# A change to a kernel

A Trainium2 kernel in raw Bass. Each change is traced through the code before it is run; then its result is given, and at the end why.

## The inputs

From the reference program:

~~~python
kernel_name = 'mk_prb_d1_jaxref_r8_7be27f'
_drawn_inputs = setup_inputs
def setup_inputs(seed: int=0):
    np.random.seed(seed)
    _w = jnp.asarray
    def _L0_attn_setup():
        import jax, jax.numpy as jnp
        import numpy as np
        N, L, D_IN, H, HD, D_OUT = (4, 256, 128, 16, 64, 128)
        DIM = H * HD
        key = jax.random.key(seed)
        ks = jax.random.split(key, 5)
        s_in = 1.0 / np.sqrt(D_IN)
        s_d = 1.0 / np.sqrt(DIM)
        return {'data': jax.random.normal(ks[0], (N, L, D_IN), jnp.float32), 'W_qkv': jax.random.uniform(ks[1], (D_IN, 3 * DIM), jnp.float32, -s_in, s_in), 'b_qkv': jax.random.uniform(ks[2], (3 * DIM,), jnp.float32, -s_in, s_in), 'W_out': jax.random.uniform(ks[3], (DIM, D_OUT), jnp.float32, -s_d, s_d), 'b_out': jax.random.uniform(ks[4], (D_OUT,), jnp.float32, -s_d, s_d)}
    _L0_attn_in = _L0_attn_setup()
    def _L0_ffn_setup():
        import jax, jax.numpy as jnp
        import numpy as np
        from jax import lax
        T, B, I, M, O = (32, 64, 128, 128, 128)
        def _xavier(key, shape):
            fan_out, fan_in = shape
            limit = float(np.sqrt(6.0 / (fan_in + fan_out)))
            return jax.random.uniform(key, shape, jnp.float32, -limit, limit)
        key = jax.random.key(seed)
        ks = jax.random.split(key, 9)
        x = jax.random.normal(ks[0], (T, B, I), jnp.float32)
        return {'x': x, 'wf': _xavier(ks[1], (M, I)), 'uf': _xavier(ks[2], (M, M)), 'bf': jnp.zeros((M,), jnp.float32), 'wi': _xavier(ks[3], (M, I)), 'ui': _xavier(ks[4], (M, M)), 'bi': jnp.zeros((M,), jnp.float32), 'wc': _xavier(ks[5], (M, I)), 'uc': _xavier(ks[6], (M, M)), 'bc': jnp.zeros((M,), jnp.float32), 'wo': _xavier(ks[7], (O, I)), 'uo': _xavier(ks[8], (O, M)), 'bo': jnp.zeros((O,), jnp.float32), 'in_c': jnp.zeros((M,), jnp.float32)}
    _L0_ffn_in = _L0_ffn_setup()
    _d = {'L0_attn_data': _L0_attn_in['data'], 'L0_attn_W_qkv': _L0_attn_in['W_qkv'], 'L0_attn_b_qkv': _L0_attn_in['b_qkv'], 'L0_attn_W_out': _L0_attn_in['W_out'], 'L0_attn_b_out': _L0_attn_in['b_out'], 'L0_ffn_wf': _L0_ffn_in['wf'], 'L0_ffn_uf': _L0_ffn_in['uf'], 'L0_ffn_bf': _L0_ffn_in['bf'], 'L0_ffn_wi': _L0_ffn_in['wi'], 'L0_ffn_ui': _L0_ffn_in['ui'], 'L0_ffn_bi': _L0_ffn_in['bi'], 'L0_ffn_wc': _L0_ffn_in['wc'], 'L0_ffn_uc': _L0_ffn_in['uc'], 'L0_ffn_bc': _L0_ffn_in['bc'], 'L0_ffn_wo': _L0_ffn_in['wo'], 'L0_ffn_uo': _L0_ffn_in['uo'], 'L0_ffn_bo': _L0_ffn_in['bo'], 'L0_ffn_in_c': _L0_ffn_in['in_c']}
    _x0 = _d['L0_attn_data']
    _d['L0_attn_data'] = jax.random.normal(jax.random.fold_in(jax.random.key(seed), 1), (8, 512, 128), dtype=_x0.dtype)
    del _x0
    return _d
def setup_inputs(seed=0):
    import zlib
    import numpy as np
    out = dict(_drawn_inputs(seed))
    spreads = {'L0_ffn_bf': (0.0, 0.736),
     'L0_ffn_bi': (0.0, 0.698),
     'L0_ffn_bc': (0.0, 0.1),
     'L0_ffn_bo': (0.0, 0.1),
     'L0_ffn_in_c': (0.0, 0.8)}
    factors = {'L0_attn_W_qkv': 3.775, 'L0_attn_b_out': 3.666}
    for name, (base, spread) in spreads.items():
        noise = np.random.default_rng([zlib.crc32(name.encode()), seed]).standard_normal(out[name].shape)
        drawn = base * np.exp(spread * noise) if base else spread * noise
        out[name] = jnp.asarray(drawn.astype(out[name].dtype))
    for name, factor in factors.items():
        out[name] = (out[name] * factor).astype(out[name].dtype)
    return out
~~~

## The kernel

This version passes the check below. Parts that the changes do not touch are left out, as marked.

~~~python
import concourse.bass as bass
from concourse import mybir
from contextlib import ExitStack
def build_block(nc, data, W_qkv, b_qkv, W_out, b_out, wf, uf, bf, wi, ui, bi, wc, uc, bc, wo, uo, bo, in_c, out):
    f32 = mybir.dt.float32
    f32r = mybir.dt.float32r
    ALU = mybir.AluOpType
    ACT = mybir.ActivationFunctionType
    AX = mybir.AxisListType
    P = 128
    N, L, D = data.shape
    DIM = W_qkv.shape[1] // 3
    PAIRS = DIM // P
    HD = P // 2
    TB = L // P
# ... lines 16 to 18 left out
    STRETCHES = PAIRS // 2
    BIASES = 3 * PAIRS + 6
    B_V, B_OUT, B_F, B_I, B_C, B_O, IN_C = 2 * PAIRS, 3 * PAIRS, 25, 26, 27, 28, 29
# ... lines 22 to 27 left out
    with ctx:
# ... lines 29 to 34 left out
        bcol = sb("bcol", [P, 32])
        bhalf = sb("bhalf", [P, 2])
        bfin = sb("bfin", [P, 1])
        probs = sb("probs", [P, 2, 2, TB, L])
        XH = sb("XH", [P, N, L], f32r)
        XL = sb("XL", [P, N, L], f32r)
        WH = sb("WH", [P, 3 * DIM], f32r)
        WL = sb("WL", [P, 3 * DIM], f32r)
        WO = sb("WO", [P, PAIRS, D])
        VALL = sb("VALL", [P, TB, DIM])
        XSH = sb("XSH", [P, L], f32r)
        XSL = sb("XSL", [P, L], f32r)
# ... lines 47 to 59 left out
        AT = sb("AT", [P, PAIRS, L])
        OT = sb("OT", [P, L])
        TG = sb("TG", [P, L])
        RES = sb("RES", [P, TB, D])
# ... lines 64 to 68 left out
        TM = sb("TM", [4 * TB, P])
        epst = sb("epst", [P, 1])
        spare = sb("spare", [P, 2])
        stats = sb("stats", [P, N, TB, 6])
        std = sb("std", [P, N, TB])
        mv = sb("mv", [P, N, TB, 2])
        rstd = sb("rstd", [P, N, TB])
        x_all = AT[:, :, :].rearrange("p n (b d) -> p n b d", d=D)
        W_raw = probs[:, 0, :, :, :].rearrange("p a b l -> p (a b l)")[:, 0:3 * DIM]
        w_raw = probs[:, 1, 0, 0:2, :].rearrange("p b (w i) -> p (b w) i", w=4)
        brow = probs[0:32, 1, 0, 2, 0:P]
        gw_half = [probs[:, 1, 1, k, :].rearrange("p (w m) -> p w m", m=P) for k in range(2)]
        state, tf, tg = OT[:, :], RES[:, :, :].rearrange("p b d -> p (b d)"), TG[:, :]
        st = ctx.enter_context(nc.psum_tensor("st", [P, 2, 2, L], f32))
# ... lines 83 to 89 stand in the diff
        value_banks = [pv[:, :], misc[:, :]]
        GATES = (0, 2, 1)
        gate_banks = [pv[:, :], mx[:, 1, :], misc[:, :]]
        x_bank = mx[:, 0, :]
        w_banks = [pv[:, :], misc[:, :]]
        passed_sp = sem("passed_sp")
        ld_x0 = sem("ld_x0")
        ld_b, ld_w, ld_wo = sem("ld_b"), sem("ld_w"), sem("ld_wo")
        ld_x = [sem("ld_x12"), sem("ld_x34"), sem("ld_x57")]
        ld_W = [sem("ld_Wq"), sem("ld_Wk"), sem("ld_Wv")]
        id0, id1, ones_set, pads_set, pads_nm, eps_set = sem("id0"), sem("id1"), sem("ones_set"), sem("pads_set"), sem("pads_nm"), sem("eps_set")
        bias_tr, bias_col, bias_half, bias_fold, bias_fin = (sem("bias_tr"), sem("bias_col"), sem("bias_half"),
                                                             sem("bias_fold"), sem("bias_fin"))
        gw_tr, gw_raw, gw_hi, gw_lo = sem("gw_tr"), sem("gw_raw"), sem("gw_hi"), sem("gw_lo")
# ... lines 104 to 112 left out
        q_done, k_done, v_done, den_done, o_done, tr_done = (
            sem("q_done"), sem("k_done"), sem("v_done"), sem("den_done"), sem("o_done"), sem("tr_done"))
        st_done, mx_done, pv_done = sem("st_done"), sem("mx_done"), sem("pv_done")
        v_evac, q_hi, k_hi, exp_done, pv_evac, o_evac = (
            sem("v_evac"), sem("q_hi"), sem("k_hi"), sem("exp_done"),
            sem("pv_evac"), sem("o_evac"))
        q_lo, k_lo, red_done, max_turned, tm_done, den_used, r16_done, rd_done, out_done = (
            sem("q_lo"), sem("k_lo"), sem("red_done"), sem("max_turned"), sem("tm_done"), sem("den_used"), sem("r16_done"),
            sem("rd_done"), sem("out_done"))
# ... lines 122 to 130 left out
        def unnormalised(first, s):
            return AT[:, s % PAIRS, :] if first or s % PAIRS >= 2 else PV2[:, s % PAIRS, :]
        def placed(n, j):
            return (STRETCHES * n + j + 1) * 32
        def batches(eng, step):
            step(0, True, False)
            with eng.Fori(1, N - 1) as n:
                step(n, False, False)
            step(N - 1, False, True)
        block = ctx.enter_context(nc.Block())
        @block.sync
        def _(sp):
# ... lines 143 to 149 left out
            sp.dma_start(WO[:, :, :], Wo_v).then_inc(ld_wo, 16)
            sp.dma_start(x_all[:, 3:5, :, :], data_t[:, 3:5, :, :]).then_inc(ld_x[1], 16)
            sp.dma_start(x_all[:, 5:N, :, :], data_t[:, 5:N, :, :]).then_inc(ld_x[2], 16)
            def stage_x(n):
                sp.wait_ge(xl_done, n + 1 if isinstance(n, int) else N)
                sp.dma_start(XSH[:, :].bitcast(f32), XH[:, n, :].bitcast(f32)).then_inc(d_xs, 16)
                sp.dma_start(XSL[:, :].bitcast(f32), XL[:, n, :].bitcast(f32)).then_inc(d_xs, 16)
# ... lines 157 to 163 left out
            def place_max(n, j):
                sp.wait_ge(tm_done, STRETCHES * n + j + 1)
                sp.sem_inc(passed_sp, 1)
                for h in range(2):
                    sp.dma_start(MROW[AUX[h], :, :].bitcast(f32).rearrange("p a (b j) -> p (a b) j", j=P),
                                 TM[2 * TB * h:2 * TB * h + 2 * TB, :]).then_inc(d_m, 16)
            def place_first(a, copied, landed):
                sp.wait_ge(copied, 1)
                for h in range(2):
                    sp.dma_start(MROW[AUX[h], a, :].bitcast(f32).rearrange("p (b j) -> p b j", j=P),
                                 TM[2 * TB * h + TB * a:2 * TB * h + TB * (a + 1), :]).then_inc(landed, 16)
# ... lines 175 to 178 left out
            def step(n, first, last):
                for j in range(STRETCHES):
                    if not first:
                        spread_divisors(n, j)
                    if j == 0 and not first:
                        sp.wait_ge(state_lo, N + 1)
                        sp.dma_start(RES[:, :, :], data_t[:, n - 1, :, :]).then_inc(d_res, 16)
                    if j == 1 and not last:
                        sp.wait_ge(v_done, 8 * n + 8)
                        sp.wait_ge(q_done, 8 * n + 8)
# ... lines 189 to 201 left out
            sp.dma_start(RES[:, :, :], data_t[:, N - 1, :, :]).then_inc(d_res, 16)
            sp.wait_ge(out_done, N)
            sp.dma_start(out_t[:, N - 1, :, :], RES[:, :, :]).then_inc(out_rows, 16)
            sp.wait_ge(out_rows, 16 * N)
        @block.gpsimd
        def _(pool):
# ... lines 208 to 224 left out
            def standardise(n):
                pool.wait_ge(rstd_done, 2 if n < 3 else 3)
                for b in range(TB):
                    nc.gpsimd.tensor_scalar(x_all[:, n, b, :], x_all[:, n, b, :], mv[:, n, b, 0:1], rstd[:, n, b:b + 1],
                                            ALU.subtract, ALU.mult).then_inc(xn_done, 1)
            def lo_gates(k):
                pool.wait_ge(gw_raw, k + 1)
                pool.wait_ge(gw_hi, k + 1)
# ... lines 233 to 239 left out
            def normalise(n, t, s, first=False):
                pool.wait_ge(rd_done, t + 1)
                pool.wait_ge(pv_evac, t + 1)
                if not first and s % PAIRS == 0:
                    pool.wait_ge(o_done, n)
                nc.gpsimd.tensor_tensor(AT[:, s % PAIRS, :], unnormalised(first, s), RD[:, s % 2, :],
                                        ALU.mult).then_inc(norm_done, 1)
            def first_sum(n, j, t, s, first):
# ... lines 248 to 253 left out
                nc.gpsimd.tensor_tensor(PSUMK[:, s % 2, :, :], e[:, :, 0, :], e[:, :, 1, :], ALU.add).then_inc(sum_part, 1)
            def second_sum(t, s):
                pool.wait_ge(exp_done, 4 * t + 3)
                pool.wait_ge(sum_part, 2 * t + 1)
                nc.gpsimd.tensor_tensor(PSUMK[:, s % 2, :, :], PSUMK[:, s % 2, :, :], probs[:, s % 2, :, 2, :],
                                        ALU.add).then_inc(sum_part, 1)
            def third_sum(t, s):
                pool.wait_ge(exp_done, 4 * t + 4)
                pool.wait_ge(sum_part, 2 * t + 2)
                nc.gpsimd.tensor_tensor(PSUMK[:, s % 2, :, :], PSUMK[:, s % 2, :, :], probs[:, s % 2, :, 3, :],
                                        ALU.add).then_inc(sum_done, 1)
            def step(n, first, last):
                for j in range(STRETCHES):
# ... lines 267 to 269 left out
                    for k in range(2):
# ... lines 271 to 273 left out
                        if first and s + k + 2 < N:
# ... lines 275 to 280 left out
                    elif not first:
# ... lines 282 to 285 left out
        def _(act):
            act.dma_start(brow[0:3 * PAIRS, :], b_qkv.rearrange("(c r) -> c r", r=P)).then_inc(ld_b, 16)
            for i, v in enumerate((b_out, bf, bi, bc, bo, in_c)):
                act.dma_start(brow[B_OUT + i:B_OUT + i + 1, :], v.rearrange("(a r) -> a r", a=1)).then_inc(ld_b, 16)
            act.wait_ge(eps_set, 1)
            nc.scalar.activation(spare[:, 0:1], epst[:, :], ACT.Sqrt)
            def deviation(n0, n1):
                act.wait_ge(bn_done, TB * n1)
                nc.scalar.activation(std[:, n0:n1, :], mv[:, n0:n1, :, 1], ACT.Sqrt, bias=epst[:, :]).then_inc(std_done, 1)
            def hi_x(n):
                act.wait_ge(xt_done, n + 1)
                nc.scalar.copy(XH[:, n, :], x_bank).then_inc(xh_done, 1)
# ... lines 298 to 300 left out
            def tanh_gate(s, k):
                g = GATES[k]
                act.wait_ge(gate_done, 3 * s + k + 1)
                nc.scalar.activation(tg if g == 2 else gate_banks[k], gate_banks[k], ACT.Tanh,
                                     bias=bcol[:, B_C:B_C + 1] if g == 2 else bhalf[:, g:g + 1],
                                     scale=1.0 if g == 2 else 0.5).then_inc(t_done, 1)
            def hi_state(step, source=misc[:, :]):
                act.wait_ge(state_done, step + 1)
                nc.scalar.copy(DH[:, :], source).then_inc(state_hi, 1)
            def keep_state(s):
                act.wait_ge(state_done, s + 2)
                nc.scalar.copy(state, misc[:, :]).then_inc(state_kept, 1)
            def tanh_h(n):
                act.wait_ge(h_done, n + 1)
                nc.scalar.activation(OT[:, :], misc[:, :], ACT.Tanh, bias=bcol[:, B_O:B_O + 1]).then_inc(ht_done, 1)
            def hi_q(t, s, source):
                act.wait_ge(q_done, t + 1)
                wait(act, st_done, 4 * t - 12)
                nc.scalar.activation(QH[:, s % 4, :], source, ACT.Identity,
                                     bias=bcol[:, s % PAIRS:s % PAIRS + 1]).then_inc(q_hi, 1)
            def hi_k(t, s, source):
                act.wait_ge(k_done, t + 1)
                wait(act, st_done, 4 * t - 12)
                nc.scalar.activation(KH[:, s % 4, :], source, ACT.Identity,
                                     bias=bcol[:, PAIRS + s % PAIRS:PAIRS + s % PAIRS + 1]).then_inc(k_hi, 1)
            def evac_v(projected, half, tb, source):
                act.wait_ge(v_done, projected)
                nc.scalar.copy(VALL[:, tb, half * L:(half + 1) * L], source).then_inc(v_evac, 1)
            def evac_pv(n, t, s):
                act.wait_ge(pv_done, t + 1)
                start = isinstance(n, int) and n == 0
                if start:
                    act.wait_ge(xt_done, s % PAIRS + 1)
                elif s in (0, 1):
                    act.wait_ge(norm_done, t - 7)
                elif s == 2:
# ... lines 337 to 345 left out
            def hi_gates(k):
                act.wait_ge(gw_tr, k + 1)
                nc.scalar.mul(gw_half[k], w_banks[k].rearrange("p (w m) -> p w m", m=P),
                              0.5 if k else 1.0).then_inc(gw_raw, 1)
                nc.scalar.mul(gwH[:, 4 * k:4 * k + 4, :], w_banks[k].rearrange("p (w m) -> p w m", m=P),
                              0.5 if k else 1.0).then_inc(gw_hi, 1)
            deviation(0, 1)
            hi_weights(0)
            hi_x(0)
            act.wait_ge(bias_tr, 1)
            nc.scalar.copy(bcol[:, 0:BIASES], misc[:, 0:BIASES]).then_inc(bias_col, 1)
            hi_weights(1)
            hi_state(0, state)
            hi_q(0, 0, first_q[0])
            hi_k(0, 0, first_k[0])
            hi_weights(2)
            hi_q(1, 1, first_q[1])
            hi_k(1, 1, first_k[1])
# ... lines 364 to 374 stand in the diff
            def evac_values(t, j):
                for k in range(2):
                    evac_v(6 + t, 1 if j < 2 else 0, 2 * (j % 2) + k, value_banks[k])
            def recur(s):
                tanh_gate(s, 0)
                if s + 1 < N:
                    hi_x(s + 1)
                tanh_gate(s, 1)
                tanh_gate(s, 2)
            def step(n, first, last):
                for j in range(STRETCHES):
                    s, t = 2 * j, 8 * n + 2 * j
                    ahead = not (last and j >= 2)
                    if not (first and j == 0):
                        evac_pv(n, t - 1, s - 1)
                    exps(t, s, 0)
                    exps(t, s, 1)
                    if first and j == 0:
                        hi_q(2, 2, first_q[2])
                        hi_k(2, 2, first_k[2])
                    exps(t, s, 2)
                    if first and j > 0:
                        evac_values(t, j)
                    exps(t, s, 3)
# ... lines 399 to 404 stand in the diff
                        recur(s)
                    for u in range(TB):
                        exps(t + 1, s + 1, u)
                    if first:
                        keep_state(s)
                        hi_state(s + 1)
                    if ahead:
                        if not first:
                            evac_values(t, j)
                        for k in range(2):
                            hi_q(t + 4 + k, s + 4 + k, q_banks[k])
# ... lines 416 to 422 stand in the diff
                    if first:
                        keep_state(s + 1)
                        hi_state(s + 2)
                    evac_pv(n, t, s)
                    if first and j == 0:
                        deviation(3, N)
            batches(act, step)
# ... lines 430 to 442 stand in the diff
            def standardise(n):
                dve.wait_ge(rstd_done, 1)
                for b in range(TB):
                    nc.vector.tensor_scalar(x_all[:, n, b, :], x_all[:, n, b, :], mv[:, n, b, 0:1], rstd[:, n, b:b + 1],
                                            ALU.subtract, ALU.mult).then_inc(xn_done, 1)
            def lo_weights(i):
                dve.wait_ge(wh_done, i + 1)
                nc.vector.tensor_tensor(WL[:, i * DIM:(i + 1) * DIM], W_raw[:, i * DIM:(i + 1) * DIM],
                                        WH[:, i * DIM:(i + 1) * DIM], ALU.subtract).then_inc(wl_done[i], 1)
            def lo_x(n):
                dve.wait_ge(xh_done, n + 1)
                nc.vector.tensor_tensor(XL[:, n, :], x_bank, XH[:, n, :], ALU.subtract).then_inc(xl_done, 1)
            def lo_state(step, source=misc[:, :]):
                dve.wait_ge(state_hi, step + 1)
                nc.vector.tensor_tensor(DL[:, :], source, DH[:, :], ALU.subtract).then_inc(state_lo, 1)
            def forget(s):
                dve.wait_ge(t_done, 3 * s + 1)
                wait(dve, state_kept, s)
                nc.vector.scalar_tensor_tensor(tf, gate_banks[0], 1.0, state, ALU.add, ALU.mult).then_inc(ab_done, 1)
            def admit(s):
                dve.wait_ge(t_done, 3 * s + 3)
                nc.vector.scalar_tensor_tensor(misc[:, :], misc[:, :], 1.0, tg, ALU.add, ALU.mult).then_inc(ab_done, 1)
            def update(s):
                dve.wait_ge(ab_done, 2 * s + 2)
                nc.vector.scalar_tensor_tensor(misc[:, :], tf, 0.5, misc[:, :], ALU.mult, ALU.add).then_inc(state_done, 1)
            def lo_k(t, s, source):
                dve.wait_ge(k_hi, t + 1)
                nc.vector.scalar_tensor_tensor(KL[:, s % 4, :], source,
                                               bcol[:, PAIRS + s % PAIRS:PAIRS + s % PAIRS + 1],
                                               KH[:, s % 4, :], ALU.add, ALU.subtract).then_inc(k_lo, 1)
            def lo_q(t, s, source):
                dve.wait_ge(q_hi, t + 1)
                nc.vector.scalar_tensor_tensor(QL[:, s % 4, :], source, bcol[:, s % PAIRS:s % PAIRS + 1],
                                               QH[:, s % 4, :], ALU.add, ALU.subtract).then_inc(q_lo, 1)
            def maxima(t, s, b, turned=0):
                wait(dve, max_turned, turned)
                dve.wait_ge(mx_done, 4 * t + b + 1)
                nc.vector.tensor_reduce(NM[:, 0:4 * TB].rearrange("p (h a b) -> p h a b", h=2, a=2)[:, :, s % 2, b],
                                        mx[:, :, :], AX.X, ALU.max, negate=True).then_inc(red_done, 1)
            def take_max(count):
                dve.wait_ge(max_turned, count + 1)
                wait(dve, d_m, 32 * count)
                nc.vector.tensor_copy(TM[:, :], mx[0:4 * TB, 0, 0:P]).then_inc(tm_done, 1)
# ... lines 486 to 505 left out
            def join(n, last=False):
                dve.wait_ge(o_done, n + 1)
                dve.wait_ge(ht_done, n + 1)
                nc.vector.scalar_tensor_tensor(OT[:, :], (mx[:, 0, :] if last else mx[:, 1, :]), bfin[:, :], OT[:, :], ALU.add,
                                               ALU.add).then_inc(o_evac, 1)
            def finish(n):
                dve.wait_ge(tr_done, n + 1)
                dve.wait_ge(d_res, 16 * n + 16)
                nc.vector.tensor_tensor(RES[:, :, :], misc[:, :].rearrange("p (b d) -> p b d", d=D), RES[:, :, :],
                                        ALU.add).then_inc(out_done, 1)
            moments(0)
            invert(0, 0, 1)
            standardise(0)
            lo_x(0)
            lo_weights(1)
            dve.wait_ge(bias_col, 1)
            nc.vector.tensor_scalar(bhalf[:, :], bcol[:, B_F:B_F + 2], 0.5, None, ALU.mult).then_inc(bias_half, 1)
            nc.vector.tensor_scalar(state, bcol[:, IN_C:IN_C + 1].to_broadcast([P, L]), 2.0, None,
                                    ALU.mult).then_inc(state_done, 1)
            moments(1)
            moments(2)
            maxima(0, 0, 0)
            lo_q(0, 0, first_q[0])
            maxima(0, 0, 1)
            lo_k(0, 0, first_k[0])
# ... lines 531 to 553 stand in the diff
                    ahead = not (last and j >= 2)
                    coming = not (last and j == 3)
                    if first and j == 0:
                        maxima(2, 2, 0, 1)
                        lo_q(3, 3, first_q[3])
                        maxima(2, 2, 1)
                        lo_k(3, 3, first_k[3])
                    elif coming:
                        maxima(t + 2, s + 2, 0, STRETCHES * n + j + 1)
                        for b in range(1, TB):
                            maxima(t + 2, s + 2, b)
                    if first:
# ... lines 566 to 578 stand in the diff
                        lo_state(s + 1)
                    if coming:
                        maxima(t + 3, s + 3, 3)
                    if ahead:
# ... lines 583 to 596 stand in the diff
                        for a in range(2):
# ... lines 598 to 612 stand in the diff
                        divisors(t + 1, s + 1, st[:, 0, 0, :], PAIRS)
                    else:
                        invert_four(n, j)
                    if first and j == 0:
                        invert(2, 3, N)
            batches(dve, step)
            dve.wait_ge(pv_done, 8 * N)
            dve.wait_ge(rd_done, 8 * N)
            nc.vector.tensor_tensor(AT[:, PAIRS - 1, :], misc[:, :], RD[:, 1, :], ALU.mult).then_inc(last_norm, 1)
            join(N - 1, True)
            finish(N - 1)
        @block.tensor
        def _(pe):
            def product(dst, terms):
# ... lines 627 to 630 left out
            def turn_x(n):
                pe.wait_ge(xn_done, TB * n + TB)
                for b in range(TB):
                    last = nc.tensor.transpose(x_bank[:, b * P:(b + 1) * P], x_all[:, n, b, :], ident[:, :])
                last.then_inc(xt_done, 1)
            def recurrence(g, n, done, at, dst=misc):
                for i, (stationary, moving) in enumerate([(gwH[:, g, :], XH[:, n, :]), (gwL[:, g, :], XH[:, n, :]),
                                                          (gwH[:, g, :], XL[:, n, :]), (gwH[:, 4 + g, :], DH[:, :]),
# ... lines 639 to 644 left out
            def project(n, s, column, done, dst):
                nn = n + s // PAIRS
                c = slice(column + (s % PAIRS) * P, column + (s % PAIRS) * P + P)
                product(dst[:, :], [(WH[:, c], XH[:, nn, :]), (WL[:, c], XH[:, nn, :]),
                                     (WH[:, c], XL[:, nn, :])]).then_inc(done, 1)
# ... lines 650 to 661 left out
            def project_pair(s, k, t, slots):
                groups = []
                for column, dst in ((0, q_banks[k]), (DIM, k_banks[k])):
                    c = slice(column + (s % PAIRS) * P, column + (s % PAIRS) * P + P)
# ... lines 666 to 670 left out
                pair_of_halves(groups, slots, p_half, (q_done, k_done))
            def project_values(t, j, slots, staged):
                half, tb = 1 if j < 2 else 0, 2 * (j % 2)
                c = slice(2 * DIM + half * L, 2 * DIM + (half + 1) * L)
                groups = []
                for k in range(2):
                    b = slice((tb + k) * P, (tb + k + 1) * P)
                    groups.append((value_banks[k], [(XSH[:, b], WH[:, c]), (XSL[:, b], WH[:, c]), (XSH[:, b], WL[:, c])]))
                if 0 in slots:
                    wait(pe, pv_evac, t)
                    if j == 2:
                        pe.wait_ge(d_xs, staged)
                if 3 in slots:
                    pe.wait_ge(v_half, t + 2)
                pair_of_halves(groups, slots, v_half, (v_done, v_done))
            def project_v(half, tb, hi=XSH, lo=XSL, dst=misc):
                c = slice(2 * DIM + half * L, 2 * DIM + (half + 1) * L)
                b = slice(tb * P, (tb + 1) * P)
                product(dst[:, :], [(hi[:, b], WH[:, c]), (lo[:, b], WH[:, c]),
                                    (hi[:, b], WL[:, c])]).then_inc(v_done, 1)
            def score_maxima(t, s, b):
                if b == 0:
                    pe.wait_ge(q_hi, t + 1)
                    pe.wait_ge(k_hi, t + 1)
                wait(pe, red_done, 4 * t + b)
                for h in range(2):
                    last = nc.tensor.matmul(mx[:, h, :], QH[OWN[h], s % 4, b * P:(b + 1) * P], KH[OWN[h], s % 4, :],
                                            start=True, stop=True)
                last.then_inc(mx_done, 1)
# ... lines 700 to 702 left out
            def scores(n, t, s, u, parts=range(4)):
                b = slice(u * P, (u + 1) * P)
                terms = ((KH, QH), (KH, QL), (KL, QH))
                if 0 in parts:
                    wait(pe, exp_done, 4 * t + u - 1)
                for i in parts:
                    if i < 3:
                        k, q = terms[i]
                        for h in range(2):
                            nc.tensor.matmul(st[:, u % 2, h, :], k[OWN[h], s % 4, b], q[OWN[h], s % 4, :],
                                             start=(i == 0), stop=False)
                    else:
                        if u == 0 and isinstance(n, int) and n == 0 and s < 2:
                            pe.wait_ge(d_m if s else d_first, 32)
                        elif u == 0 and s % 2 == 0:
                            pe.wait_ge(d_m, placed(n, s // 2))
                        for h in range(2):
                            last = nc.tensor.matmul(st[:, u % 2, h, :], ONEROW[OWN[h], :], MROW[OWN[h], s % 2, :],
                                                    start=False, stop=True)
                        last.then_inc(st_done, 1)
            def values(n, t, s, blocks=range(TB)):
                for kb in blocks:
                    for h in range(2):
                        last = nc.tensor.matmul(value_banks[s % 2][OWN[h], :],
                                                VALL[:, kb, s * P + h * HD:s * P + (h + 1) * HD],
                                                probs[:, s % 2, h, kb, :], start=(kb == 0), stop=(kb == TB - 1))
                    if kb == TB - 1:
# ... lines 730 to 743 left out
            def project_out(dst, pairs=range(PAIRS)):
                for c in pairs:
                    last = nc.tensor.matmul(dst, WO[:, c, :], AT[:, c, :], start=(c == 0), stop=(c == PAIRS - 1))
                if c == PAIRS - 1:
                    last.then_inc(o_done, 1)
            def turn_out(n):
                pe.wait_ge(o_evac, n + 1)
                for b in range(TB):
                    last = nc.tensor.transpose(misc[:, b * P:(b + 1) * P], OT[:, b * P:(b + 1) * P], ident[:, :])
# ... lines 753 to 760 left out
                nc.tensor.matmul(mx[0:HD, 0, 0:P], NM[:, :], ident[:, :], start=True, stop=True).then_inc(first_turned, 1)
            turn_x(0)
            pe.wait_ge(ld_b, 16 * 7)
            nc.tensor.transpose(misc[:, 0:BIASES], brow[0:BIASES, :], ident[0:BIASES, 0:BIASES]).then_inc(bias_tr, 1)
            pe.wait_ge(xl_done, 1)
            pe.wait_ge(wl_done[0], 1)
            project(0, 0, 0, q_done, first_q[0])
            pe.wait_ge(wl_done[1], 1)
            project(0, 0, DIM, k_done, first_k[0])
            project(0, 1, 0, q_done, first_q[1])
            score_maxima(0, 0, 0)
            project(0, 1, DIM, k_done, first_k[1])
            score_maxima(0, 0, 1)
            pe.wait_ge(bias_col, 1)
# ... lines 775 to 792 stand in the diff
            pe.wait_ge(pads_set, 4)
            pe.wait_ge(d_xs, 32)
            def gates(s, evacuated):
                pe.wait_ge(xl_done, s + 1)
                recurrence(0, s, gate_done, s, gate_banks[0])
                pe.wait_ge(red_done, evacuated)
                if s + 1 < N:
                    turn_x(s + 1)
                recurrence(2, s, gate_done, s, gate_banks[1])
                recurrence(1, s, gate_done, s, gate_banks[2])
            def step(n, first, last):
                for j in range(STRETCHES):
                    s, t = 2 * j, 8 * n + 2 * j
                    ahead = not (last and j >= 2)
                    coming = not (last and j == 3)
                    if first and j == 0:
                        pe.wait_ge(first_tm, 1)
                        score_maxima(1, 1, 0)
# ... lines 811 to 830 stand in the diff
                        pe.wait_ge(exp_done, 3)
                        project(0, 3, 0, q_done, first_q[3])
# ... lines 833 to 844 stand in the diff
                        pe.wait_ge(q_lo, 4)
                        pe.wait_ge(k_lo, 4)
                        scores(0, 1, 1, 0)
                        pe.wait_ge(t_done, 2)
                        pe.wait_ge(xl_done, 2)
                        score_maxima(2, 2, 2)
                        scores(0, 1, 1, 1)
                        score_maxima(2, 2, 3)
                        scores(0, 1, 1, 2)
                        score_maxima(3, 3, 0)
                        scores(0, 1, 1, 3)
                        score_maxima(3, 3, 1)
                    elif coming:
# ... lines 858 to 860 left out
                        elif j == 2:
                            pe.wait_ge(o_evac, n)
                        score_maxima(t + 2, s + 2, 0)
                        pe.wait_ge(q_lo, t + 4)
                        pe.wait_ge(k_lo, t + 4)
                    if not (first and j == 0):
                        scores(n, t, s, 0)
                    if first and j == 0:
                        pass
                    elif first:
                        scores(n, t, s, 1, (0, 1, 2))
                        score_maxima(t + 2, s + 2, 1)
                        scores(n, t, s, 1, (3,))
                        project_values(t, j, (0, 1, 2), 64)
                        scores(n, t, s, 2, (0, 1))
                        score_maxima(t + 2, s + 2, 2)
                        scores(n, t, s, 2, (2, 3))
                        project_values(t, j, (3, 4, 5), 0)
                        scores(n, t, s, 3, (0, 1))
                        score_maxima(t + 2, s + 2, 3)
                        scores(n, t, s, 3, (2, 3))
                        pe.wait_ge(v_evac, 6 + t)
                        gates(s, 4 * (t + 3))
                        scores(n, t + 1, s + 1, 0)
                        pe.wait_ge(t_done, 3 * s + 2)
                        pe.wait_ge(xl_done, s + 2)
                        score_maxima(t + 3, s + 3, 0)
                        scores(n, t + 1, s + 1, 1)
                        scores(n, t + 1, s + 1, 2)
                        scores(n, t + 1, s + 1, 3, (0, 1))
                        score_maxima(t + 3, s + 3, 1)
                        scores(n, t + 1, s + 1, 3, (2, 3))
                    else:
                        staged = 32 * n + 64
                        pe.wait_ge(four_turned, fours(n, j) - 1)
                        scores(n, t, s, 1)
                        if coming:
                            score_maxima(t + 2, s + 2, 1)
                        if ahead:
                            project_values(t, j, (0,), staged)
                        scores(n, t, s, 2)
                        scores(n, t, s, 3, (0, 1))
                        if coming:
                            score_maxima(t + 2, s + 2, 2)
                        if ahead:
                            project_values(t, j, (1,), staged)
                        scores(n, t, s, 3, (2, 3))
                        scores(n, t + 1, s + 1, 0)
                        if coming:
                            score_maxima(t + 2, s + 2, 3)
                        if ahead:
                            project_values(t, j, (2,), staged)
                        scores(n, t + 1, s + 1, 1)
                        scores(n, t + 1, s + 1, 2, (0, 1))
                        if coming:
                            score_maxima(t + 3, s + 3, 0)
                        scores(n, t + 1, s + 1, 2, (2, 3))
                        if ahead:
                            project_values(t, j, (3,), staged)
                        scores(n, t + 1, s + 1, 3)
                        if coming:
                            score_maxima(t + 3, s + 3, 1)
                    if ahead:
                        project_pair(s + 4, 0, t, (0, 1, 2))
                        if not first:
                            project_values(t, j, (4, 5), 0)
                        project_pair(s + 5, 1, t, (0, 1))
                    if coming:
                        score_maxima(t + 3, s + 3, 2)
                    if ahead:
                        project_pair(s + 5, 1, t, (2,))
                        project_pair(s + 4, 0, t, (3, 4, 5))
                        project_pair(s + 5, 1, t, (3, 4, 5))
                    if coming:
                        score_maxima(t + 3, s + 3, 3)
                    if first:
# ... lines 937 to 946 stand in the diff
                    if j == 2 and not first:
                        pe.wait_ge(v_evac, 6 + t) if ahead else pe.wait_ge(pv_evac, t)
                        turn_out(n - 1)
                    if last and j == 3:
                        pe.wait_ge(pv_evac, t)
                        recurrence(3, N - 1, h_done, N)
                        pe.wait_ge(norm_done, 8 * N - 4)
                        project_out(mx[:, 0, :], range(PAIRS - 4))
                        pe.wait_ge(norm_done, 8 * N - 2)
                        project_out(mx[:, 0, :], range(PAIRS - 4, PAIRS - 2))
                    if first:
                        pe.wait_ge(ab_done, 2 * s + 3)
                    elif ahead:
                        pe.wait_ge(v_evac, 6 + t)
# ... lines 961 to 963 left out
                    pe.wait_ge(v_evac, 8 * n + (4 if j < 2 else 8))
                    values(n, t, s, (0, 1))
                    if coming:
                        if first:
                            pe.wait_ge(xl_done, min(s + 3, N))
                        turn_max(t + 2)
                    values(n, t, s, (2, 3))
                    merged = not (first and j < 3) and not (last and j == 3)
                    if not merged:
                        if first:
                            pe.wait_ge(t_done, 3 * s + 5)
                        if coming:
                            pe.wait_ge(red_done, 4 * (t + 4))
                        sums(t, s, mx[:, 1, :])
# ... lines 978 to 984 stand in the diff
                    elif last and j == 3:
                        pe.wait_ge(ht_done, N)
                    pe.wait_ge(exp_done, 4 * t + 8)
                    if merged:
                        values(n, t + 1, s + 1, (0, 1))
                        if ahead:
                            pe.wait_ge(k_lo, t + 6)
                        four_sums(t)
                        values(n, t + 1, s + 1, (2, 3))
                    elif coming:
                        values(n, t + 1, s + 1, (0, 1))
                        pe.wait_ge(tm_done, STRETCHES * n + j + 2)
                        sums(t + 1, s + 1, mx[:, 0, :])
# ... lines 998 to 1002 left out
            pe.wait_ge(norm_done, 8 * N - 1)
            project_out(mx[:, 0, :], (PAIRS - 2,))
            pe.wait_ge(last_norm, 1)
            project_out(mx[:, 0, :], (PAIRS - 1,))
            turn_out(N - 1)
# ... lines 1008 to 1026 left out
~~~

## The check

Each version is built for the chip and then run in the instruction-level simulator with its race detector on. The run must end, and the outputs must be finite and agree with the reference within bounds. A version can fail by a data race, a semaphore race, a deadlock, NaN or inf, wrong values, a read of memory that it has not written, or a refusal by the build. The simulator fills memory that was never written with NaN and refuses most reads of bytes that still belong to an earlier tile.

## Change 1, to the kernel above

~~~diff
--- before.py
+++ after.py
@@ -83,7 +83,7 @@
         mx = ctx.enter_context(nc.psum_tensor("mx", [P, 2, L], f32))
         pv = ctx.enter_context(nc.psum_tensor("pv", [P, L], f32))
         misc = ctx.enter_context(nc.psum_tensor("misc", [P, L], f32))
-        first_v = [pv[:, :], misc[:, :], pv[:, :], misc[:, :]]
+        first_v = [misc[:, :], pv[:, :], misc[:, :], pv[:, :]]
         first_q = [st[:, 0, 0, :], st[:, 1, 0, :], pv[:, :], st[:, 0, 0, :]]
         first_k = [st[:, 0, 1, :], st[:, 1, 1, :], misc[:, :], st[:, 0, 1, :]]
         q_banks, k_banks = [st[:, 0, 0, :], st[:, 1, 0, :]], [st[:, 0, 1, :], st[:, 1, 1, :]]
@@ -364,11 +364,8 @@
             for k in range(2):
                 hi_gates(k)
             deviation(1, 3)
-            for tb in range(2):
-                evac_v(tb + 1, 0, tb, first_v[tb])
             nc.scalar.activation(spare[:, 1:2], epst[:, :], ACT.Exp)
-            for tb in range(2, TB):
-                evac_v(tb + 1, 0, tb, first_v[tb])
+            evac_v(1, 0, 0, first_v[0])
             act.wait_ge(bias_half, 1)
             for i in range(3):
                 act.wait_ge(wl_done[i], 1)
@@ -399,6 +396,8 @@
                     if first and j == 0:
                         hi_q(3, 3, first_q[3])
                         hi_k(3, 3, first_k[3])
+                        for tb in range(1, TB):
+                            evac_v(tb + 1, 0, tb, first_v[tb])
                         evac_values(t, j)
                         act.wait_ge(gw_lo, 2)
                     if first:
@@ -416,7 +415,7 @@
                             hi_k(t + 4 + k, s + 4 + k, k_banks[k])
                     if first:
                         recur(s + 1)
-                    if j == 0 and not first:
+                    if j == 1 and not first:
                         tanh_h(n - 1)
                     if last and j == 3:
                         tanh_h(N - 1)
@@ -430,13 +429,17 @@
         @block.vector
         def _(dve):
             nc.vector.memset(epst[:, :], EPS).then_inc(eps_set, 1)
-            def moments(n):
+            def spread(n, blocks=range(TB)):
                 dve.wait_ge(ld_x[(n - 1) // 2 if n < 5 else 2] if n else ld_x0, 16)
-                for b in range(TB):
+                for b in blocks:
                     nc.vector.bn_stats(stats[:, n, b, :], x_all[:, n, b, :]).then_inc(bn_part, 1)
+            def aggregate(n):
                 for b in range(TB):
                     dve.wait_ge(bn_part, TB * n + b + 1)
                     nc.vector.bn_aggr(mv[:, n, b, :], stats[:, n, b, :]).then_inc(bn_done, 1)
+            def moments(n):
+                spread(n)
+                aggregate(n)
             def invert(k, n0, n1):
                 dve.wait_ge(std_done, k + 1)
                 nc.vector.reciprocal(rstd[:, n0:n1, :], std[:, n0:n1, :]).then_inc(rstd_done, 1)
@@ -531,23 +534,24 @@
             maxima(0, 0, 2)
             lo_q(1, 1, first_q[1])
             maxima(0, 0, 3)
+            dve.wait_ge(bias_fold, 1)
+            nc.vector.tensor_tensor(bfin[:, :], pv[:, 0:1], bcol[:, B_OUT:B_OUT + 1], ALU.add).then_inc(bias_fin, 1)
             dve.wait_ge(first_turned, 1)
             nc.vector.tensor_copy(TM[:, :], mx[0:4 * TB, 0, 0:P]).then_inc(first_tm, 1)
             lo_k(1, 1, first_k[1])
-            dve.wait_ge(bias_fold, 1)
-            nc.vector.tensor_tensor(bfin[:, :], pv[:, 0:1], bcol[:, B_OUT:B_OUT + 1], ALU.add).then_inc(bias_fin, 1)
             invert(1, 1, 3)
             maxima(1, 1, 0)
             lo_state(0, state)
             maxima(1, 1, 1)
-            moments(3)
-            moments(4)
+            spread(3, (0, 1))
             maxima(1, 1, 2)
             lo_q(2, 2, first_q[2])
             maxima(1, 1, 3)
             lo_k(2, 2, first_k[2])
             dve.wait_ge(d_first, 32)
             take_max(0)
+            spread(3, (2, 3))
+            aggregate(3)
             def step(n, first, last):
                 for j in range(STRETCHES):
                     s, t = 2 * j, 8 * n + 2 * j
@@ -566,13 +570,20 @@
                         forget(s)
                         lo_x(s + 1)
                         if j == 0:
-                            moments(5)
+                            moments(4)
                         admit(s)
                         update(s)
                     if first and j == 0:
                         maxima(2, 2, 2)
+                        spread(5, (0, 1))
                         maxima(2, 2, 3)
-                    if coming:
+                        spread(5, (2, 3))
+                        maxima(3, 3, 0)
+                        aggregate(5)
+                        maxima(3, 3, 1)
+                        spread(6, (0, 1))
+                        maxima(3, 3, 2)
+                    elif coming:
                         for b in range(TB - 1):
                             maxima(t + 3, s + 3, b)
                     if first:
@@ -583,14 +594,13 @@
                         for k in range(2):
                             lo_q(t + 4 + k, s + 4 + k, q_banks[k])
                             lo_k(t + 4 + k, s + 4 + k, k_banks[k])
+                            if j == 2 and not first and k == 0:
+                                finish(n - 1)
                     if first:
                         forget(s + 1)
                         if s + 2 < N:
                             lo_x(s + 2)
                         admit(s + 1)
-                    if first and j == 0:
-                        for m in range(6, N):
-                            moments(m)
                     if not first and j != 1 and coming:
                         take_max(STRETCHES * n + j + 1)
                     if not first:
@@ -598,15 +608,20 @@
                             fill_divisors(n, j, t, a)
                     if j == 1 and not first:
                         join(n - 1)
-                    if j == 2 and not first:
+                    if j == 2 and not first and not ahead:
                         finish(n - 1)
                     if first or j == 1:
                         take_max(STRETCHES * n + j + 1)
                     if first:
                         update(s + 1)
+                        if j == 0:
+                            spread(6, (2, 3))
+                            aggregate(6)
                         lo_state(s + 2)
                     if first and j < 3:
                         divisors(t, s, mx[:, 1, :], t + 1)
+                        if j == 0:
+                            moments(7)
                         divisors(t + 1, s + 1, mx[:, 0, :], t + 2)
                     elif last and j == 3:
                         divisors(t, s, mx[:, 1, :], PAIRS - 1)
@@ -775,18 +790,22 @@
             for k in range(2):
                 turn_gates(k)
             score_maxima(0, 0, 2)
+            def fold_bias(pairs):
+                for c in pairs:
+                    last = nc.tensor.matmul(pv[:, 0:1], WO[:, c, :], bcol[:, B_V + c:B_V + c + 1],
+                                            start=(c == 0), stop=(c == PAIRS - 1))
+                if c == PAIRS - 1:
+                    last.then_inc(bias_fold, 1)
+            pe.wait_ge(ld_wo, 16)
+            pe.wait_ge(gw_hi, 1)
+            pe.wait_ge(gw_raw, 1)
+            fold_bias(range(4))
+            score_maxima(0, 0, 3)
+            fold_bias(range(4, PAIRS))
             pe.wait_ge(wl_done[2], 1)
-            for tb in range(2):
-                pe.wait_ge(gw_hi, tb + 1)
-                pe.wait_ge(gw_raw, tb + 1)
-                project_v(0, tb, XH[:, 0, :], XL[:, 0, :], first_v[tb])
-            score_maxima(0, 0, 3)
-            pe.wait_ge(ld_wo, 16)
-            pe.wait_ge(v_evac, 1)
-            for c in range(PAIRS):
-                last = nc.tensor.matmul(pv[:, 0:1], WO[:, c, :], bcol[:, B_V + c:B_V + c + 1],
-                                        start=(c == 0), stop=(c == PAIRS - 1))
-            last.then_inc(bias_fold, 1)
+            pe.wait_ge(gw_hi, 2)
+            pe.wait_ge(gw_raw, 2)
+            project_v(0, 0, XH[:, 0, :], XL[:, 0, :], first_v[0])
             pe.wait_ge(pads_nm, 1)
             turn_first()
             pe.wait_ge(ones_set, 1)
@@ -811,20 +830,18 @@
                         pe.wait_ge(q_lo, 1)
                         pe.wait_ge(k_lo, 1)
                         scores(0, 0, 0, 0, (0, 1, 2))
+                        scores(0, 0, 0, 1, (0,))
+                        score_maxima(1, 1, 1)
                         pe.wait_ge(q_lo, 2)
                         pe.wait_ge(k_lo, 2)
-                        scores(0, 0, 0, 1, (0, 1, 2))
+                        scores(0, 0, 0, 1, (1, 2))
                         pe.wait_ge(bias_fin, 1)
-                        project_v(0, 2, XH[:, 0, :], XL[:, 0, :], first_v[2])
-                        score_maxima(1, 1, 1)
-                        pe.wait_ge(v_evac, 2)
-                        project_v(0, 3, XH[:, 0, :], XL[:, 0, :], first_v[3])
+                        project(0, 2, 0, q_done, first_q[2])
                         scores(0, 0, 0, 0, (3,))
                         scores(0, 0, 0, 1, (3,))
-                        pe.wait_ge(v_evac, TB)
-                        project(0, 2, 0, q_done, first_q[2])
+                        score_maxima(1, 1, 2)
+                        pe.wait_ge(v_evac, 1)
                         project(0, 2, DIM, k_done, first_k[2])
-                        score_maxima(1, 1, 2)
                         scores(0, 0, 0, 2)
                         score_maxima(1, 1, 3)
                         scores(0, 0, 0, 3)
@@ -833,12 +850,17 @@
                         project(0, 3, DIM, k_done, first_k[3])
                         turn_max(0)
                         pe.wait_ge(q_lo, 3)
+                        project_v(0, 1, XH[:, 0, :], XL[:, 0, :], first_v[1])
                         pe.wait_ge(k_lo, 3)
-                        project_values(0, 0, (0, 1, 2), 64)
+                        project_v(0, 2, XH[:, 0, :], XL[:, 0, :], first_v[2])
                         pe.wait_ge(tm_done, 1)
                         score_maxima(2, 2, 0)
+                        pe.wait_ge(v_evac, 2)
+                        project_v(0, 3, XH[:, 0, :], XL[:, 0, :], first_v[3])
+                        pe.wait_ge(v_evac, 4)
+                        project_values(0, 0, (0, 1, 2), 64)
+                        score_maxima(2, 2, 1)
                         project_values(0, 0, (3, 4, 5), 0)
-                        score_maxima(2, 2, 1)
                         pe.wait_ge(v_evac, 6)
                         pe.wait_ge(gw_lo, 2)
                         gates(0, 10)
@@ -937,10 +959,9 @@
                         pe.wait_ge(ab_done, 2 * s + 2)
                         pe.wait_ge(state_kept, s + 1)
                         gates(s + 1, 4 * (t + 4))
-                    if j == 0 and not first:
+                    if j == 1 and not first:
                         pe.wait_ge(v_evac, 6 + t)
                         recurrence(3, n - 1, h_done, N)
-                    if j == 1 and not first:
                         pe.wait_ge(red_done, 4 * (t + 4))
                         pe.wait_ge(norm_done, 8 * n)
                         project_out(mx[:, 1, :])
@@ -978,7 +999,7 @@
                     if first:
                         pe.wait_ge(state_lo, s + 3)
                         pe.wait_ge(state_kept, s + 2)
-                    elif j == 0:
+                    elif j == 1:
                         pe.wait_ge(ht_done, n)
                     elif j == 2:
                         pe.wait_ge(out_done, n)
~~~

### Trace

1. Hunks in diff order.
- `first_v` swaps to misc, pv, misc, pv.
- ACT prologue: only `evac_v(1,...)` remains. The other three evacuations move into step(0), j=0, after `hi_k(3,3)`. `tanh_h(n - 1)` moves from j=0 to j=1.
- DVE: `moments` splits into `spread` and `aggregate` (stats, mv, `bn_part`, `bn_done`). The `bfin` sum moves ahead of `first_tm`. The moments of n = 3 to 7 are respread, and `finish(n - 1)` moves between the lo pairs at j=2.
- PE prologue: the bias fold (pv column 0) runs in two parts before a single `project_v(0, 0)` into misc.
- PE step(0), j=0: `scores(0,0,0,1)` is split around `score_maxima(1,1,1)`, and the projections are reordered over pv and misc.
- PE: `recurrence(3, n-1)` and its `ht_done` wait move from j=0 to j=1.

2. Fold. pv was `w_banks[0]`, read by ACT in `hi_gates(0)`. `pe.wait_ge(gw_hi, 1)` and `gw_raw, 1` precede `fold_bias(range(4))`, so those reads are over. bcol is covered by `pe.wait_ge(bias_col, 1)` and WO by `ld_wo` 16. The first call ends at c=3 with no increment, and the second ends at c=7 and increments `bias_fold` once. `score_maxima(0,0,3)` between the two calls writes mx, not the pv bank, so it does not clear pv's bits.

3. First value. `project_v(0,0)` writes misc = `w_banks[1]` after `gw_hi` 2 and `gw_raw` 2. ACT reads it at `v_done` 1, giving `v_evac` 1. `project(0,2,DIM)` writes misc only after `pe.wait_ge(v_evac, 1)`. That reuse is closed.

4. `bfin` order. DVE reaches the `bias_fold` wait after `maxima(0,0,3)`. PE's fold needs only `red_done` 3 (for score block 3) and ACT's gate copies, so there is no cycle. `project(0,2,0)` writes pv after `pe.wait_ge(bias_fin, 1)`, so DVE's read of pv[:, 0:1] is over.

5. Split scores, by bank. PE before the split:
- `pe.wait_ge(first_tm, 1)`
- `score_maxima(1,1,0)`, which waits `q_hi` 2, `k_hi` 2 and `red_done` 4
- `q_lo` 1 and `k_lo` 1
- `scores(0,0,0,0,(0,1,2))` into st[:,0,0] and st[:,0,1]

The latter two banks are `first_q[0]` and `first_k[0]`. Their ACT reads are covered by `q_hi`/`k_hi`, and their DVE reads by `q_lo` 1 and `k_lo` 1. Closed for those banks.

6. Next comes the new line `scores(0, 0, 0, 1, (0,))`. With u=1 it executes `matmul(st[:, 1, h, :], ..., start=True)` for h=0 and 1. Its own wait is `exp_done` at 4*0+1-1 = 0, which holds nothing. st[:,1,0] is `first_q[1]` and st[:,1,1] is `first_k[1]`. Who may still read them? ACT's `hi_q(1,1)` and `hi_k(1,1)` are finished by `q_hi` 2 and `k_hi` 2. DVE's `lo_q(1,1, first_q[1])` and `lo_k(1,1, first_k[1])` remain.

7. DVE order after the change: `maxima(0,0,2)`, `lo_q(1,1)`, `maxima(0,0,3)` giving `red_done` 4, the bfin sum, the TM copy giving `first_tm` 1, then `lo_k(1,1)` giving `k_lo` 2, then `invert(1,1,3)` and `maxima(1,1,0)` giving `red_done` 5. `lo_q(1,1)` stands before `maxima(0,0,3)` and `first_tm` on the strict FIFO Vector queue, so the h=0 bank may be counted as over. `lo_k(1,1)` stands after `first_tm`. None of `first_tm` 1, `red_done` 4, `q_lo` 1 or `k_lo` 1 implies it.

8. Does another wait in between cover it? `pads_nm`, `ones_set`, `pads_set` and `d_xs` 32 concern pads and the staged x; `d_xs` follows `xl_done` 1, an early DVE event. `score_maxima(1,1,1)` waits `red_done` 5, which would imply `lo_k(1,1)`, but it is issued after the new matmuls. The waits `q_lo` 2 and `k_lo` 2 also now follow them. Before the change, both stood ahead of every write of `scores(0,0,0,1,...)`.

9. Consequence: PE overwrites st[:,1,1,:] while DVE's read of the same bytes as `first_k[1]` is unordered. If PE comes first, KL for pair 1 is built from scores instead of the K projection. If they overlap, it is the same bank and quadrants, which the Trainium skill's PSUM page gives as a collision between a TensorE write and a VectorE access. The distance in time is about eight matmuls against one DVE instruction, but no semaphore fixes it.

10. Remaining values. `project_v(0,1)` writes pv after `q_lo` 3, and `project_v(0,2)` writes misc after `k_lo` 3. `project_v(0,3)` rewrites pv after `v_evac` 2, and `project_values` starts after `v_evac` 4. ACT's order `hi_q(3,3)`, `hi_k(3,3)`, evacuations 2 to 4, then two more yields `v_evac` 6 as awaited. These are closed.

11. Moments. `bn_part` rises through 3, 4, 5, 6, 7 in groups of four. `aggregate(5)` waits up to 24, which is met after both halves of `spread(5)`. `deviation(3, N)` waits `bn_done` 32, met after `moments(7)`, and `invert(2,3,N)` comes later on DVE. PE's `gates(0, 10)` needs `red_done` 10, reached by `maxima(2,2,1)`. No cycle shows.

12. Later batches. `recurrence(3)`, `tanh_h` and the `ht_done` wait all move together to j=1. `join` at j=1 follows, and `turn_out` is at j=2. `finish` after the first lo pair needs `tr_done`, and `turn_out` precedes the reuse of misc. Some surrounding lines are left out; nothing printed breaks.

13. Weighing: the st[:,1,1] overwrite before `k_lo` 2 is present on every schedule as an unordered pair and occurs early, in the first stretch. No deadlock or build fault precedes it. The forecast is that the race detector reports a data race between PE's first part of score block 1 and DVE's `lo_k(1,1)`.

Verdict before the run: it fails with a data race (chance of passing: 5 in 100).

### Result

The version failed with a data race.

~~~text
PsumBankConflict: PSUM bank conflict (core 0): PE WRITE(st) and the earlier DVE READ(st) both use PSUM bank 3, partitions 0-31, and nothing orders them: the earlier instruction is DVE instruction #44 and engine PE is only synchronized with DVE instructions through #43.
Prior Instruction I-1593 : DVE TensorScalarPtr wait:S[k_hi]>=2 out=[dt.float32r@KL_set+512:[[2048, 128], [1, 512]]] in=[dt.float32@st_set+1536:[[2048, 128], [1, 512]], dt.float32@bcol_set+9:[[32, 128], [1, 1]], dt.float32r@KH_set+512:[[2048, 128], [1, 512]]] op0=AluOpType.add reverse0=False op1=AluOpType.subtract reverse1=False apply_transpose=False is_tensor_scalar_addr=False is_scalar_tensor_tensor=True is_tensor_tensor_scan=False negate_second_output=False  update:S[k_lo]++1
Current Instruction I-2473 :  PE Matmult out=[dt.float32@st_set+1536:[[2048, 128], [1, 512]]] in=[dt.float32r@QH_set+131072:[[2048, 64], [1, 512]], dt.float32r@KH_set+131200:[[2048, 64], [1, 128]]] start_tensor_calc=True stop_tensor_calc=False tile_size=(64, 128) tile_position=(64, 0) 
~~~

## Trying a fix

Steps 6 to 9 found it. DVE #44 is `lo_k(1, 1, first_k[1])` (bcol column 9, `S[k_lo]++`); `st_set+1536`, bank 3, is `st[:, 1, 1, :]`. The PE write is `scores(0, 0, 0, 1, (0,))`, h=1, ordered only through #43. `k_lo` 2 must precede it.

~~~diff
--- before.py
+++ after.py
@@ -831,8 +831,8 @@
                         pe.wait_ge(k_lo, 1)
                         scores(0, 0, 0, 0, (0, 1, 2))
+                        pe.wait_ge(q_lo, 2)
+                        pe.wait_ge(k_lo, 2)
                         scores(0, 0, 0, 1, (0,))
                         score_maxima(1, 1, 1)
-                        pe.wait_ge(q_lo, 2)
-                        pe.wait_ge(k_lo, 2)
                         scores(0, 0, 0, 1, (1, 2))
                         pe.wait_ge(bias_fin, 1)
~~~

`k_lo` 2 now orders `lo_k(1, 1)` before the first write to either bank of score block 1, and the split stays. `lo_k(1, 1)` stands right after the TM copy and needs only `k_hi` 2, which `score_maxima(1, 1, 0)` already awaits, so no cycle arises. The later pv, misc and `finish` reorderings trace as closed. The remaining risk is a second fault resting on the left-out lines. Chance of passing: 86 in 100.

The patched version passed the check.

The run confirms that ordering `lo_k(1, 1)` before block 1's first write clears the reported conflict, and that the whole patched version passes, although it was not run on a chip. The patch cures the fault by awaiting the read's own completion count. It keeps the split and gives up only starting part 0 before that read ends. `q_lo` 2 adds no order here. No hunk was tested alone.

## Why change 1 failed

The Trainium skill's PSUM page decides it: a TensorE write and a VectorE read in one bank and quadrant must be ordered. By that page an overlap on the chip raises `PSUM_COLLISION` and spoils the read; a write that came first would give KL wrong data. Before the change, `k_lo` 2 stood ahead of all of block 1's matmuls. No chip run shows how often either would happen.

The trace in hindsight. The forecast made before the change was run was right, and for the reported cause. Steps 6 to 8 decided it, and they hold. Recounted: `score_maxima(1,1,0)` needs `red_done` 4, `score_maxima(1,1,1)` needs 5, and the DVE queue puts `lo_k(1,1)` between those two increments.

Step 4 is too narrow where it says that the fold needs "only" `red_done` 3 and the gate copies: PE also waits for `ld_wo` 16 there. That is the completion of a load, and the patched version ran to its end, so the step's finding of no cycle stands.

Step 1 is too broad on `finish(n - 1)`: in the last batch, where `ahead` is false at j=2, it keeps its old place. Step 12 leaned partly on left-out lines. The patched version keeps the rest of the change, so it settles for this check that the fold, the value projections, the moments and the later batches hold together.

To carry over. When a PE write to PSUM is issued earlier, check for each bank it writes, here h=1 as well as h=0, that waits which order the last access there of every other engine still stand before the first matmul. A wait that needs that access, or a later compute instruction on the same engine's queue, orders it. A wait that an earlier instruction on that queue can meet does not cover it.
